# Rescheduling of block turnover in a fused graph-attention kernel: order of score, transpose and row-sum work, seeding of the running maximum, and choice of joined units

A Trainium2 kernel in raw Bass, reviewed for correctness before it was run.

## The reference

~~~python
import numpy as np
import jax
import jax.numpy as jnp
def _softmax(x, axis=-1):
    return jax.nn.softmax(x, axis=axis)
def _gelu(x):
    return jax.nn.gelu(x, approximate=True)
def _silu(x):
    return jax.nn.silu(x)
def _sigmoid(x):
    return jax.nn.sigmoid(x)
def _layernorm(x, axis=-1, eps=1e-05):
    m = jnp.mean(x, axis=axis, keepdims=True)
    v = jnp.var(x, axis=axis, keepdims=True)
    return (x - m) / jnp.sqrt(v + eps)
def _scatter_add(tgt, idx, src, axis=0):
    return tgt.at[idx].add(src)
def _segment_sum(src, seg, n):
    return jax.ops.segment_sum(src, seg, n)
kernel_name = 'mk_adj_preln_d1_adj_r2_1bc152'
def setup_inputs(seed: int=0):
    np.random.seed(seed)
    _w = jnp.asarray
    def _rec_inputs():
        import jax
        import jax.numpy as jnp
        _gk = jax.random.key(seed)
        x = -0.0002928 + 1 * jax.random.normal(jax.random.fold_in(_gk, 1), (4096, 256), jnp.float32)
        _w = (1.0 + jnp.arange(4096, dtype=jnp.float32)) ** (-0.5)
        _w = _w / _w.mean()
        _pij = jnp.clip(0.00195312 * _w[:, None] * _w[None, :], 0.0, 1.0)
        _a = jax.random.uniform(jax.random.fold_in(_gk, 2), (4096, 4096)) < _pij
        _a = jnp.logical_or(_a, jnp.swapaxes(_a, -1, -2))
        _a = jnp.logical_or(_a, jnp.eye(4096, dtype=bool))
        _af = _a.astype(jnp.float32)
        _af = _af * jax.random.uniform(jax.random.fold_in(_gk, 3), (4096, 4096), jnp.float32, 0.05, 5.41998)
        adj = _af
        return (x, adj)
    x, adj = _rec_inputs()
    def _L0_gnn_setup():
        import jax, jax.numpy as jnp
        import numpy as np
        N = 4096
        D = 256
        key = jax.random.key(seed)
        ks = jax.random.split(key, 6)
        s = 1.0 / np.sqrt(D)
        return {'x': jax.random.normal(ks[0], (N, D), jnp.float32), 'spatial_encoding': jax.random.normal(ks[1], (N, N), jnp.float32), 'edge_encoding': jax.random.normal(ks[2], (N, N), jnp.float32), 'Wq': jax.random.normal(ks[3], (D, D), jnp.float32) * s, 'bq': jnp.zeros((D,), jnp.float32), 'Wk': jax.random.normal(ks[4], (D, D), jnp.float32) * s, 'bk': jnp.zeros((D,), jnp.float32), 'Wv': jax.random.normal(ks[5], (D, D), jnp.float32) * s, 'bv': jnp.zeros((D,), jnp.float32)}
    _L0_gnn_all = _L0_gnn_setup()
    _L0_gnn_in = {k: v for k, v in _L0_gnn_all.items() if k in ('Wq', 'bq', 'Wk', 'bk', 'Wv', 'bv')}
    del _L0_gnn_all
    return {'x': x, 'adj': adj, 'L0_gnn_Wq': _L0_gnn_in['Wq'], 'L0_gnn_bq': _L0_gnn_in['bq'], 'L0_gnn_Wk': _L0_gnn_in['Wk'], 'L0_gnn_bk': _L0_gnn_in['bk'], 'L0_gnn_Wv': _L0_gnn_in['Wv'], 'L0_gnn_bv': _L0_gnn_in['bv']}
def reference(x, adj, L0_gnn_Wq, L0_gnn_bq, L0_gnn_Wk, L0_gnn_bk, L0_gnn_Wv, L0_gnn_bv):
    import jax
    import jax.numpy as jnp
    def _L0_gnn_ref(x, spatial_encoding, edge_encoding, Wq, bq, Wk, bk, Wv, bv):
        import jax, jax.numpy as jnp
        import numpy as np
        N = 4096
        D = 256
        q = x @ Wq.T + bq
        k = x @ Wk.T + bk
        v = x @ Wv.T + bv
        scale = 1.0 / jnp.sqrt(jnp.asarray(q.shape[-1], q.dtype))
        a = q @ k.T * scale + spatial_encoding + edge_encoding
        attn = jax.nn.softmax(a, axis=-1)
        return attn @ v
    h = jnp.maximum(_layernorm(x, axis=-1), 0.0)
    x = x + _L0_gnn_ref(h, adj, adj, L0_gnn_Wq, L0_gnn_bq, L0_gnn_Wk, L0_gnn_bk, L0_gnn_Wv, L0_gnn_bv)
    return x
_drawn_inputs = setup_inputs
def setup_inputs(seed=0):
    import zlib
    import numpy as np
    out = dict(_drawn_inputs(seed))
    spreads = {'L0_gnn_bq': (0.0, 0.71), 'L0_gnn_bk': (0.0, 0.8), 'L0_gnn_bv': (0.0, 0.1)}
    factors = {}
    for name, (base, spread) in spreads.items():
        noise = np.random.default_rng([zlib.crc32(name.encode()), seed]).standard_normal(out[name].shape)
        drawn = base * np.exp(spread * noise) if base else spread * noise
        out[name] = jnp.asarray(drawn.astype(out[name].dtype))
    for name, factor in factors.items():
        out[name] = (out[name] * factor).astype(out[name].dtype)
    return out
~~~

## The kernel before

This version passed the check below.

Parts that the change does not touch are left out, as marked.

~~~python
import concourse.bass as bass
from concourse import mybir
from contextlib import ExitStack
def graph_attention_kernel(nc, x_groups, adj_units, w_pack, b_pack, bv, out):
    f32 = mybir.dt.float32
    f32r = mybir.dt.float32r
    ALU = mybir.AluOpType
    ACT = mybir.ActivationFunctionType
    AX = mybir.AxisListType
    P = 128
    D = 256
    DB = D // P
    GROUPS, _, GT, _ = x_groups.shape
    TILES = GROUPS * GT
    BLOCKS, UNITS = adj_units.shape[0], adj_units.shape[1]
    QB = adj_units.shape[4]
    QS = QB // P
    KT = adj_units.shape[3]
    BANK = KT * QB
    STEPS = BLOCKS * UNITS
    LAG = UNITS + 5
    JOINED = (3, 7, 9, 11)
    SUM_UNITS = tuple(u for u in range(1, UNITS) if u + 1 not in JOINED)
    HOLD = (STEPS - 5,)
    WARM = 20
    Q1_GROUP = 3
    SPLIT_PARTS = 4
    PARTS = GROUPS + 1
    XB = 3
    RING = 24
    PB = 3
    FIRST = UNITS
    EPS = 1e-5
    QSCALE = 0.5 * float(D) ** -0.5
    WB = 2 * DB * D + DB * D
    VW = D + 2
    ctx = ExitStack()
    with ctx:
        def sb(name, shape, dt=f32, within=ctx):
            return within.enter_context(nc.sbuf_tensor(name, shape, dt))
        def sem(name):
            return ctx.enter_context(nc.semaphore(name))
        hT = sb("hT", [P, 2, DB, TILES * P], f32r)
        v = sb("v", [P, TILES, 2 * D], f32r)
        qhl = sb("qhl", [P, 2, 2, DB, QB], f32r)
        G = sb("G", [P, 2, DB, D], f32r)
        ident = sb("ident", [P, P])
        bv_rows = sb("bv_rows", [P, D])
        sums = sb("sums", [P, BANK])
        row_max = sb("row_max", [P, QS])
        row_shift = sb("row_shift", [P, QS])
        max_rows = sb("max_rows", [P, QS, P])
        m_row = sb("m_row", [P, QB])
        row_sum = sb("row_sum", [P, QS])
        row_terms = sb("row_terms", [P, TILES])
        query_bias = sb("query_bias", [P, DB])
        term_bias = sb("term_bias", [P, 1])
        inv_sum = sb("inv_sum", [P, QS])
        ring_a = sb("ring_a", [P, FIRST, BANK])
        with ExitStack() as early:
            wqk = sb("wqk", [P, 2, 2, DB, D], f32r, early)
# ... lines 62 to 83 left out
        ps = ctx.enter_context(nc.psum_tensor("ps", [P, 8, BANK], f32))
        S_BANK, E_BANK, O_BANK, A_BANK, X_BANK = 0, 2, 4, 6, 7
        HT_BANK, V_BANKS = 2, (4, 6)
# ... lines 87 to 89 left out
        bk_pair = bias_cols[:, DB:3 * DB].rearrange("p (k n) -> p k n", k=DB)
        def slot(s):
            n = s % RING
            return ring_a[:, n, :] if n < FIRST else ring_b[:, n - FIRST, :]
        def slot_tiles(s):
            return slot(s).rearrange("p (k q) -> p k q", k=KT)
        def rows(g):
            return x_third[:, :, :] if g % XB == 2 else x_pair[:, g % XB]
        def part_of(p):
            if p < 2:
                return 0, range(p * GT // 2, (p + 1) * GT // 2)
            return p - 1, range(GT)
        def v_bank(g, pair):
            return V_BANKS[0 if g == GROUPS - 1 else pair]
        def o_bank(b):
            return S_BANK if b == BLOCKS - 1 else O_BANK
        def to_gpsimd(w):
            return w // UNITS < BLOCKS - 1
        def sum_count(w):
            b, u = w // UNITS, w % UNITS
            return b * len(SUM_UNITS) + sum(n <= u for n in SUM_UNITS)
        def pair_count(w):
            b, u = w // UNITS, w % UNITS
            return b * len(JOINED) + sum(n <= u for n in JOINED)
        def direct_count(w):
            return (BLOCKS - 1) * len(JOINED) + w % UNITS + 1
        def due(s):
            return None if s in HOLD else s - LAG - sum(h < s for h in HOLD)
        def bank_tiles(n):
            return ps[:, n, :].rearrange("p (k q) -> p k q", k=KT)
        s_w = [sem(f"w{c}_loaded") for c in "qk"]
        s_wv = sem("wv_biases_loaded")
# ... lines 122 to 138 left out
        s_glo = sem("G_lo_written")
        s_bmm = sem("wq_bk_wk_bq_done")
        s_bqk = sem("bq_bk_done")
        s_term = sem("term_bias_written")
        s_uhi = sem("wq_bk_hi_written")
        s_ulo = sem("wq_bk_lo_written")
        s_stat = sem("bn_stats_done")
        s_mv = sem("mean_var_ready")
        s_ve = sem("var_eps_ready")
        s_rstd = sem("rstd_ready")
        s_mm = sem("minus_mean_ready")
        s_off = sem("offset_ready")
        s_norm = sem("x_normalized")
        s_norm2 = sem("two_x_tiles_normalized")
        s_vfull = sem("v_copied")
        s_ht = sem("h_transposed")
        s_hhi = sem("h_hi_written")
        s_hlo = sem("h_lo_written")
        s_vmm = sem("v_projected")
        s_vhi = sem("v_hi_written")
        s_vlo = sem("v_lo_written")
        s_qmm = sem("q_projected")
        s_qhi = sem("q_hi_written")
        s_qlo = sem("q_lo_written")
        s_score = sem("scores_done")
        s_add = sem("logits_written")
        s_acc = sem("running_max_written")
        s_cols = sem("key_halves_joined")
        s_turn = sem("max_turned")
        s_red = sem("row_max_reduced")
        s_shift = sem("row_max_shifted")
        s_rows = sem("row_max_spread")
        s_bcast = sem("row_max_broadcast")
        s_m = sem("row_max_in_rows")
        s_sub = sem("max_subtracted")
        s_exp = sem("exp_written")
        s_exp2 = sem("exp_in_slot")
        s_pair = sem("exp_added_to_slot")
        s_sum = sem("slot_summed")
        s_scols = sem("sums_joined")
        s_sturn = sem("sums_turned")
        s_sred = sem("row_sum_reduced")
        s_phi = sem("p_hi_written")
        s_plo = sem("p_lo_written")
        s_pv = sem("pv_done")
        s_inv = sem("inv_sum_ready")
        s_xb = sem("x_res_biased")
        s_fin = sem("result_ready")
        s_pv0 = sem("first_query_tile_done")
        s_mid = sem("high_sums_added")
        s_fin0 = sem("first_query_tile_ready")
        block = ctx.enter_context(nc.Block())
        @block.sync
        def _(sp):
            def load_adj(s):
                w = s - RING
                if w >= 0 and w % UNITS in JOINED:
                    sp.wait_ge(s_exp, w + 1)
                elif w >= 0:
                    sp.wait_ge(s_sum, sum_count(w if w % UNITS in SUM_UNITS else w + 1))
                sp.dma_start(slot(s), adj_units[s // UNITS, s % UNITS].rearrange("p k q -> p (k q)"))\
                    .then_inc(s_adj[s % RING], 16)
            def load_x(g):
                if g == 2:
                    sp.wait_ge(s_g, 1)
                if g >= XB:
                    sp.wait_ge(s_ht, DB * (g - XB + 2))
                sp.dma_start(rows(g), x_groups[g]).then_inc(s_x[g % XB], 16)
            def load_x_res(b):
                if b > 0:
                    sp.wait_ge(s_out, 16 * b)
                sp.dma_start(x_res[:, :, :], x_groups[b * QS // GT, :, b * QS % GT:b * QS % GT + QS])\
                    .then_inc(s_xr, 16)
            def store(b):
                sp.wait_ge(s_fin, b + 1)
                sp.dma_start(out[b], x_res[:, :, :]).then_inc(s_out, 16)
            for j in range(GT):
                if j == GT // 2:
                    sp.wait_ge(s_x0[0], 16)
# ... lines 218 to 234 left out
            for s in range(RING - 2, RING):
                load_adj(s)
            for s in range(RING, STEPS + UNITS):
                if s < STEPS:
                    load_adj(s)
                b, u = (s - RING) // UNITS, (s - RING) % UNITS
                if b >= 1 and u == 2:
                    store(b - 1)
                if u == 4:
# ... lines 244 to 246 left out
            for i in range(QS):
                sp.wait_ge((s_fin0, s_fin)[i], BLOCKS)
                sp.dma_start(out[BLOCKS - 1, :, i], x_res[:, i]).then_inc(s_out, 16)
            sp.wait_ge(s_out, 16 * (BLOCKS - 1 + QS))
        @block.gpsimd
        def _(pool):
# ... lines 253 to 294 left out
            def sum_slot(w):
                b, u = w // UNITS, w % UNITS
                if u == 1:
                    if b > 0:
                        pool.wait_ge(s_scols, b)
                    pool.wait_ge(s_exp2, w + 1 - pair_count(w))
                    nc.gpsimd.tensor_tensor(sums[:, :], slot(w - 1), slot(w), ALU.add).then_inc(s_sum, 1)
                    return
                if u in JOINED:
                    pool.wait_ge(s_pair, pair_count(w))
                else:
                    pool.wait_ge(s_exp2, w + 1 - pair_count(w))
                pool.wait_ge(s_sum, sum_count(w) - 1)
                nc.gpsimd.tensor_tensor(sums[:, :], sums[:, :], slot(w - 1 if u in JOINED else w), ALU.add)\
                    .then_inc(s_sum, 1)
            def sums_due(w):
                b, u = w // UNITS, w % UNITS
                if u == UNITS - 1:
                    return (w - 3, w - 2)
                if u == 1:
                    return (w - 3, w - 2)
                if u in (0, 2):
                    return ()
                return (w - 3,)
            pool.wait_ge(s_bv, 16)
            for w in range(STEPS):
                b, u = w // UNITS, w % UNITS
                subtract_max(w)
                for n in sums_due(w):
                    if n >= 0 and n % UNITS in SUM_UNITS and to_gpsimd(n):
                        sum_slot(n)
                if u == UNITS - 4:
# ... lines 327 to 330 left out
        def _(pe):
# ... lines 332 to 334 left out
            def transpose_h(p):
                g, tiles = part_of(p)
                if p != 1 and p < SPLIT_PARTS:
                    pe.wait_ge(s_norm2, max(p, 1))
                if p > 0:
# ... lines 340 to 346 left out
            def split_product(dst, lhs, rhs):
                n = 0
                for ib in range(DB):
                    for a, c in ((0, 0), (0, 1), (1, 0)):
                        last = nc.tensor.matmul(dst, lhs(a, ib), rhs(c, ib), start=(n == 0), stop=(n == 3 * DB - 1))
                        n += 1
                return last
            def multiply_weights():
                pe.wait_ge(s_nhi, 2)
                for a, c in ((0, 0), (0, 1), (1, 0)):
                    if (a, c) == (0, 1):
                        pe.wait_ge(s_nlo, 2)
                    for m in range(DB):
                        for ob in range(DB):
                            last = nc.tensor.matmul(ps[:, V_BANKS[1] + m, 0:D], wqk[:, 0, a, ob, m * P:(m + 1) * P],
                                                    wqk[:, 1, c, ob, :], start=(a + c + ob == 0),
                                                    stop=(a == 1 and ob == DB - 1))
                last.then_inc(s_g, 1)
            def multiply_biases():
# ... lines 366 to 394 left out
            def project_v(g, pair):
                if g > 0:
                    pe.wait_ge(s_vhi, 2 * g + pair if v_bank(g, pair) != V_BANKS[pair] else 2 * (g - 1) + pair + 1)
                for n in range(2):
                    t = GT * g + 2 * pair + n
# ... lines 400 to 402 left out
                last.then_inc(s_vmm, 1)
            def scores(s):
                b, u = s // UNITS, s % UNITS
                if u == 0:
                    pe.wait_ge(s_qlo, b + 1)
                if s >= 2:
                    pe.wait_ge(s_add, s - 1)
                for k in range(KT):
                    at = (KT * u + k) * P
# ... lines 412 to 414 left out
                last.then_inc(s_score, 1)
            def turn_max(b):
                pe.wait_ge(s_cols, b + 1)
                if b == 0:
                    pe.wait_ge(s_vhi, 2 * GROUPS - 2)
                if b + 1 < BLOCKS:
                    pe.wait_ge(s_qlo, b + 2)
                if b >= 2:
                    pe.wait_ge(s_sred, b - 1)
                for i in range(QS):
                    last = nc.tensor.transpose(ps[:, X_BANK, i * P:(i + 1) * P], max_rows[:, i, :],
                                               ident[:, :])
                last.then_inc(s_turn, 1)
            def spread_max(b):
                pe.wait_ge(s_rows, b + 1)
                for i in range(QS):
                    last = nc.tensor.transpose(ps[:, X_BANK, i * P:(i + 1) * P], max_rows[:, i, :], ident[:, :])
                last.then_inc(s_bcast, 1)
            def turn_sums(b):
                pe.wait_ge(s_scols, b + 1)
                pe.wait_ge(s_m, min(b + 2, BLOCKS))
                for i in range(QS):
                    last = nc.tensor.transpose(ps[:, X_BANK, i * P:(i + 1) * P], max_rows[:, i, :], ident[:, :])
                last.then_inc(s_sturn, 1)
            def weigh_values(w):
                b, u = w // UNITS, w % UNITS
                if w == 0:
                    pe.wait_ge(s_vlo, 2 * GROUPS)
                if u == 0 and b == BLOCKS - 1:
                    pe.wait_ge(s_add, STEPS)
                pe.wait_ge(s_plo, w + 1)
                for i in range(QS):
                    if u == 0 and 0 < b < BLOCKS - 1:
                        pe.wait_ge((s_fin0, s_fin)[i], b)
                    for k in range(KT):
                        n = KT * u + k
                        hi = p_hi[:, w % PB, k, i * P:(i + 1) * P]
                        lo = p_lo[:, w % PB, k, i * P:(i + 1) * P]
                        at = o_bank(b) + i
                        if n < TILES - 1:
                            nc.tensor.matmul(ps[:, at, :], hi, v[:, n, :], start=(n == 0), stop=False)
                        last = nc.tensor.matmul(ps[:, at, 0:D], lo, v[:, n, 0:D], start=False, stop=False)
                    if u == UNITS - 1:
                        last = nc.tensor.matmul(ps[:, at, :], hi, v[:, n, :], start=False, stop=True)
                    if u == UNITS - 1 and i == 0:
                        last.then_inc(s_pv0, 1)
                last.then_inc(s_pv, 1)
            multiply_weights()
            transpose_h(0)
            multiply_biases()
            pe.wait_ge(s_glo, 1)
            pe.wait_ge(s_hlo, 1)
            project_q(0)
            multiply_bias_pair()
            transpose_h(1)
            pe.wait_ge(s_ulo, 1)
            project_v(0, 0)
            scores(0)
            transpose_h(2)
            pe.wait_ge(s_term, 1)
            project_v(0, 1)
            scores(1)
            for g in range(1, GROUPS):
                if g + 1 < GROUPS:
                    transpose_h(g + 2)
                pe.wait_ge(s_hlo, g + 2)
                project_v(g, 0)
                scores(2 * g)
                if g == Q1_GROUP:
                    pe.wait_ge(s_vhi, 2 * g)
                    project_q(1)
                    scores(2 * g + 1)
                    pe.wait_ge(s_qlo, 2)
                    project_v(g, 1)
                elif g + 1 < GROUPS:
                    project_v(g, 1)
                    scores(2 * g + 1)
            scores(FIRST - 1)
            for s in range(FIRST, STEPS + LAG + len(HOLD)):
                b, u = s // UNITS, s % UNITS
                if s < STEPS:
                    scores(s)
                if s == FIRST:
                    project_v(GROUPS - 1, 1)
                if u == 0 and b <= BLOCKS:
                    turn_max(b - 1)
                if u == 1 and b <= BLOCKS:
                    spread_max(b - 1)
                if u == UNITS // 2 and b + 1 < BLOCKS:
                    project_q(b + 1)
                if s not in HOLD and due(s) >= 0:
                    if due(s) % UNITS == UNITS - 1 and due(s) < STEPS - 1:
                        turn_sums(due(s) // UNITS)
                    weigh_values(due(s))
            turn_sums(BLOCKS - 1)
        @block.scalar
        def _(act):
            for w in range(2):
                nc.scalar.dma_start(w_all[:, w * DB * D:(w + 1) * DB * D], w_pack[:, w * DB * D:(w + 1) * DB * D])\
                    .then_inc(s_w[w], 16)
            nc.scalar.dma_start(w_all[:, 2 * DB * D:], w_pack[:, 2 * DB * D:WB]).then_inc(s_wv, 16)
            nc.scalar.dma_start(bias_cols[:, :], b_pack).then_inc(s_bc, 16)
            for w in range(2):
                act.wait_ge(s_w[w], 16)
                nc.scalar.copy(wqk[:, w, 0], wqk_nat[:, w]).then_inc(s_nhi, 1)
            def h_hi(p):
                g, tiles = part_of(p)
                act.wait_ge(s_ht, DB * p + DB)
                nc.scalar.activation(hT[:, 0, :, (g * GT + tiles[0]) * P:(g * GT + tiles[-1] + 1) * P],
                                     ps[:, HT_BANK:HT_BANK + DB, tiles[0] * P:(tiles[-1] + 1) * P],
                                     ACT.Relu).then_inc(s_hhi, 1)
            def normalize(p):
                g, tiles = part_of(p)
                if 1 < p < SPLIT_PARTS:
                    tiles = tiles[GT // 2:]
                act.wait_ge(s_off, p + 1)
                for j in tiles:
                    last = nc.scalar.activation(rows(g)[:, j], rows(g)[:, j], ACT.Identity,
                                                bias=offset[:, g % XB, j:j + 1], scale=rstd[:, g % XB, j:j + 1])
                last.then_inc(s_norm, 1)
            def q_hi(b):
                act.wait_ge(s_qmm, b + 1)
                if b >= 2:
                    act.wait_ge(s_score, UNITS * (b - 1))
                for ob in range(DB):
                    nc.scalar.activation(qhl[:, b % 2, 0, ob, :], ps[:, X_BANK, ob * QB:(ob + 1) * QB], ACT.Identity,
                                         bias=query_bias[:, ob:ob + 1]).then_inc(s_qhi, 1)
            def v_hi(g, pair):
                act.wait_ge(s_vmm, 2 * g + pair + 1)
                if g > 0:
                    act.wait_ge(s_vlo, 2 * (g - 1) + pair + 1)
                t = GT * g + 2 * pair
                at = ps[:, v_bank(g, pair):v_bank(g, pair) + 2, :]
                nc.scalar.copy(v_full[:, pair], at[:, :, 0:D])
                nc.scalar.copy(v[:, t:t + 2, 0:D], at[:, :, 0:D])
                nc.scalar.activation(row_terms[:, t:t + 2], at[:, :, D], ACT.Identity, bias=term_bias[:, :],
                                     scale=QSCALE).then_inc(s_vhi, 1)
            act.wait_ge(s_wv, 16)
            nc.scalar.copy(wv_T[:, 0, :, 0:D], wv_nat).then_inc(s_whi, 1)
            act.wait_ge(s_g, 1)
            nc.scalar.mul(G[:, 0], ps[:, V_BANKS[1]:V_BANKS[1] + DB, 0:D], QSCALE).then_inc(s_ghi, 1)
            h_hi(0)
            act.wait_ge(s_bmm, 1)
            nc.scalar.mul(query_bias[:, :], ps[:, V_BANKS[0], 2 * DB:3 * DB], QSCALE)
            nc.scalar.copy(wv_T[:, 0, :, D:VW], ps[:, V_BANKS[0], 0:2 * DB].rearrange("p (i n) -> p i n", n=2))\
                .then_inc(s_uhi, 1)
            act.wait_ge(s_uhi, 1)
            normalize(1)
            q_hi(0)
            act.wait_ge(s_bqk, 1)
            nc.scalar.mul(term_bias[:, :], ps[:, V_BANKS[1], 0:1], QSCALE).then_inc(s_term, 1)
            h_hi(1)
            normalize(2)
            act.wait_ge(s_wlo, 1)
            act.wait_ge(s_term, 1)
            v_hi(0, 0)
            h_hi(2)
            v_hi(0, 1)
            normalize(3)
            for g in range(1, GROUPS):
                if g + 1 < GROUPS:
                    h_hi(g + 2)
                v_hi(g, 0)
                if g == Q1_GROUP:
                    q_hi(1)
                if g + 2 < GROUPS:
                    normalize(g + 3)
                v_hi(g, 1)
            def exponential(w):
                act.wait_ge(s_sub, w + 1)
                if w >= 2:
                    act.wait_ge(s_plo, w - 1)
                if w >= 2 and ((w - 2) % UNITS in JOINED or not to_gpsimd(w - 2)):
                    act.wait_ge(s_pair, pair_count(w - 2) if to_gpsimd(w - 2) else direct_count(w - 2))
                nc.scalar.activation(ps[:, E_BANK + w % 2, :], slot(w), ACT.Exp, scale=2.0).then_inc(s_exp, 1)
                if to_gpsimd(w) and w % UNITS not in JOINED:
                    act.wait_ge(s_exp, w + 1)
                    nc.scalar.activation(slot(w), slot(w), ACT.Exp, scale=2.0).then_inc(s_exp2, 1)
            def write_p_hi(w):
                act.wait_ge(s_exp, w + 1)
                if w >= PB:
                    act.wait_ge(s_pv, w - PB + 1)
                nc.scalar.copy(p_hi[:, w % PB], bank_tiles(E_BANK + w % 2)).then_inc(s_phi, 1)
            def keep_max(b):
                act.wait_ge(s_bcast, b + 1)
                if b > 0:
                    act.wait_ge(s_sub, UNITS * b)
                nc.scalar.copy(m_row[:, :], ps[:, X_BANK, 0:QB]).then_inc(s_m, 1)
            for s in range(FIRST, STEPS + LAG + len(HOLD)):
                b, u = s // UNITS, s % UNITS
                if s not in HOLD and 0 <= due(s) + 1 < STEPS:
                    write_p_hi(due(s) + 1)
                if u == 1 and b <= BLOCKS:
                    keep_max(b - 1)
                if s not in HOLD and 0 <= due(s) + 2 < STEPS:
                    exponential(due(s) + 2)
                if u == UNITS // 2 and b + 1 < BLOCKS:
                    q_hi(b + 1)
        @block.vector
        def _(dve):
            def tile_stats(g, j):
                if g == 0:
                    dve.wait_ge(s_x0[j], 16)
                elif j == 0:
                    dve.wait_ge(s_mv, g + 1)
                    dve.wait_ge(s_x[g % XB], 16 * (g // XB + (1 if g % XB else 0)))
                nc.vector.bn_stats(stats[:, j], rows(g)[:, j]).then_inc(s_stat, 1)
            def part_stats(p):
                g, tiles = part_of(p)
                dve.wait_ge(s_stat, GT * g + tiles[-1] + 1)
                for j in tiles:
                    last = nc.vector.bn_aggr(mean_var[:, g % XB, j], stats[:, j])
                last.then_inc(s_mv, 1)
            def normalize(p):
                g, tiles = part_of(p)
                dve.wait_ge(s_rstd, p + 1)
                for j in tiles[:GT // 2]:
                    last = nc.vector.tensor_scalar(rows(g)[:, j], rows(g)[:, j], mean_var[:, g % XB, j, 0:1],
                                                   rstd[:, g % XB, j:j + 1], ALU.subtract, ALU.mult)
                last.then_inc(s_norm2, 1)
            def h_lo(p):
                g, tiles = part_of(p)
                dve.wait_ge(s_hhi, p + 1)
                hi, lo = (hT[:, a, :, (g * GT + tiles[0]) * P:(g * GT + tiles[-1] + 1) * P] for a in range(2))
                nc.vector.scalar_tensor_tensor(lo, ps[:, HT_BANK:HT_BANK + DB, tiles[0] * P:(tiles[-1] + 1) * P], 0.0,
                                               hi.bitcast(f32), ALU.max, ALU.subtract).then_inc(s_hlo, 1)
            def q_lo(b):
                dve.wait_ge(s_qhi, DB * b + DB)
                for ob in range(DB):
                    last = nc.vector.scalar_tensor_tensor(qhl[:, b % 2, 1, ob, :],
                                                          ps[:, X_BANK, ob * QB:(ob + 1) * QB],
                                                          query_bias[:, ob:ob + 1], qhl[:, b % 2, 0, ob, :].bitcast(f32),
                                                          ALU.add, ALU.subtract)
                last.then_inc(s_qlo, 1)
            def add_adj(s):
                dve.wait_ge(s_score, s + 1)
                dve.wait_ge(s_adj[s % RING], 16 * (s // RING + 1))
                nc.vector.tensor_tensor(slot(s), ps[:, S_BANK + s % 2, :], slot(s), ALU.add).then_inc(s_add, 1)
            def running_max(s):
                b, u = s // UNITS, s % UNITS
                if u == 0:
                    return
                dve.wait_ge(s_add, s + 1)
                kept = sums[:, :] if b == 0 else ps[:, A_BANK, :]
                first = slot(s - 1) if u == 1 else kept
                if u < UNITS - 1:
                    nc.vector.tensor_tensor(kept, first, slot(s), ALU.max)
                    return
                if b > 0:
                    dve.wait_ge(s_bcast, b)
                if b > 1:
                    dve.wait_ge(s_sturn, b - 1)
                kept_half, new_half = (a.rearrange("p (k i n) -> p k i n", k=KT, i=QS) for a in (kept, slot(s)))
                rows_max = max_rows[:, :, :]
                nc.vector.tensor_tensor(rows_max, kept_half[:, 0], new_half[:, 0], ALU.max).then_inc(s_acc, 1)
                dve.wait_ge(s_acc, 2 * b + 1)
                nc.vector.tensor_tensor(rows_max, kept_half[:, 1], rows_max, ALU.max).then_inc(s_acc, 1)
                dve.wait_ge(s_acc, 2 * b + 2)
                nc.vector.tensor_tensor(rows_max, rows_max, new_half[:, 1], ALU.max).then_inc(s_cols, 1)
            def reduce_max(b):
                dve.wait_ge(s_turn, b + 1)
                nc.vector.tensor_reduce(out=row_max[:, :], in_=ps[:, X_BANK, 0:QB].rearrange("p (i k) -> p i k", i=QS),
                                        axis=AX.X, op=ALU.max).then_inc(s_red, 1)
                term = row_terms[:, QS * b:QS * b + QS]
                dve.wait_ge(s_red, b + 1)
                nc.vector.tensor_tensor(row_shift[:, :], row_max[:, :], term, ALU.add).then_inc(s_shift, 1)
                dve.wait_ge(s_shift, b + 1)
                wide = [a.rearrange("p (i one) -> p i one", one=1).broadcast_to([P, QS, P])
                        for a in (row_shift[:, :], term)]
                nc.vector.tensor_tensor(max_rows[:, :, :], wide[0], wide[1], ALU.subtract).then_inc(s_rows, 1)
            def write_p_lo(w):
                dve.wait_ge(s_phi, w + 1)
                e = bank_tiles(E_BANK + w % 2)
                nc.vector.tensor_tensor(p_lo[:, w % PB], e, p_hi[:, w % PB].bitcast(f32), ALU.subtract)\
                    .then_inc(s_plo, 1)
                if not to_gpsimd(w):
                    sum_directly(w)
                elif w % UNITS in JOINED:
                    dve.wait_ge(s_exp2, w - pair_count(w) + 1)
                    nc.vector.tensor_tensor(slot(w - 1), ps[:, E_BANK + w % 2, :], slot(w - 1), ALU.add)\
                        .then_inc(s_pair, 1)
            def sum_directly(w):
                e = ps[:, E_BANK + w % 2, :]
                if w % UNITS == 0:
                    dve.wait_ge(s_scols, BLOCKS - 1)
                    nc.vector.tensor_copy(sums[:, :], e).then_inc(s_pair, 1)
                else:
                    dve.wait_ge(s_pair, direct_count(w) - 1)
                    nc.vector.tensor_tensor(sums[:, :], e, sums[:, :], ALU.add).then_inc(s_pair, 1)
            def join_sums(b):
                if b < BLOCKS - 1:
                    dve.wait_ge(s_sum, sum_count(UNITS * b + UNITS - 1))
                    dve.wait_ge(s_bcast, b + 2)
                else:
                    dve.wait_ge(s_pair, direct_count(STEPS - 1))
                    dve.wait_ge(s_sturn, b)
                halves = sums[:, :].rearrange("p (k i n) -> p k i n", k=KT, i=QS)
                nc.vector.tensor_tensor(max_rows[:, :, :], halves[:, 0], halves[:, 1], ALU.add).then_inc(s_scols, 1)
            def reduce_sums(b):
                dve.wait_ge(s_sturn, b + 1)
                nc.vector.tensor_reduce(out=row_sum[:, :],
# ... lines 716 to 748 left out
                                           G[:, 0].bitcast(f32), ALU.mult, ALU.subtract).then_inc(s_glo, 1)
            h_lo(0)
            for j in range(GT):
                tile_stats(1, j)
            part_stats(2)
            dve.wait_ge(s_uhi, 1)
            nc.vector.tensor_tensor(wv_T[:, 1, :, D:VW], ps[:, V_BANKS[0], 0:2 * DB].rearrange("p (i n) -> p i n", n=2),
                                    wv_T[:, 0, :, D:VW].bitcast(f32), ALU.subtract).then_inc(s_ulo, 1)
            q_lo(0)
            h_lo(1)
            normalize(2)
            for j in range(GT):
                tile_stats(2, j)
            part_stats(3)
            h_lo(2)
            normalize(3)
            add_adj(0)
            for j in range(GT):
                tile_stats(3, j)
            part_stats(4)
            for g in range(1, GROUPS):
                if g + 1 < GROUPS:
                    h_lo(g + 2)
                add_adj(2 * g - 1)
                if g + XB < GROUPS:
                    for j in range(GT):
                        tile_stats(g + XB, j)
                running_max(2 * g - 1)
                if g + XB < GROUPS:
                    part_stats(g + XB + 1)
                if g == Q1_GROUP:
                    q_lo(1)
                add_adj(2 * g)
                running_max(2 * g)
            add_adj(FIRST - 1)
            for s in range(FIRST, STEPS + LAG + len(HOLD) + 1):
                b, u = s // UNITS, s % UNITS
                if s not in HOLD and 0 < due(s) < STEPS and due(s) % UNITS == 0:
                    finish(due(s) // UNITS - 1)
                if s not in HOLD and 0 <= due(s) < STEPS - 1 and due(s) % UNITS == UNITS - 1:
                    join_sums(due(s) // UNITS)
                if s - 1 < STEPS:
                    running_max(s - 1)
                if u == 1 and b <= BLOCKS:
                    reduce_max(b - 1)
                if s not in HOLD and 0 <= due(s) + 1 < STEPS:
                    write_p_lo(due(s) + 1)
                if s not in HOLD and 0 <= due(s) < STEPS - 1 and due(s) % UNITS == UNITS - 1:
                    reduce_sums(due(s) // UNITS)
                if s < STEPS:
                    add_adj(s)
                if u == UNITS // 2 and b + 1 < BLOCKS:
                    q_lo(b + 1)
            join_sums(BLOCKS - 1)
            reduce_sums(BLOCKS - 1)
            finish(BLOCKS - 1)
def kernel(**inputs):
    import numpy as np
    import concourse.bacc as bacc
    from concourse.bass_utils import run_bass_kernel_spmd
    P, QB, KT, GT = 128, 256, 2, 4
    x = np.asarray(inputs["x"])
    adj = np.asarray(inputs["adj"])
    n, d = x.shape
    wq, wk, wv = (np.asarray(inputs[f"L0_gnn_W{c}"]) for c in "qkv")
    bq, bk, bv = (np.asarray(inputs[f"L0_gnn_b{c}"]) for c in "qkv")
    def halves(a):
        return a.reshape(d // P, P, -1).transpose(1, 0, 2).reshape(P, -1)
    pad = np.zeros((P, d // P, 2), np.float32)
    pad[:, :, 0] = bk.reshape(d // P, P).T
    arrays = {
        "in_x": np.ascontiguousarray(x.reshape(-1, GT, P, d).transpose(0, 2, 1, 3)),
        "in_adj": np.ascontiguousarray(
            adj.reshape(n // QB, QB, n // (KT * P), KT, P).transpose(0, 2, 4, 3, 1)),
        "in_w": np.ascontiguousarray(np.concatenate(
            [halves(wq), halves(wk), halves(wv.T)], axis=1)),
        "in_b": np.ascontiguousarray(np.concatenate([bq.reshape(d // P, P).T, pad.reshape(P, -1)], axis=1)),
        "in_bv": np.ascontiguousarray(bv),
    }
    nc = bacc.Bacc("TRN2", target_bir_lowering=False, num_devices=1)
    args = [nc.dram_tensor(k, a.shape, mybir.dt.from_np(a.dtype), kind="ExternalInput").ap()
            for k, a in arrays.items()]
    out = nc.dram_tensor("out", [n // QB, P, QB // P, d], mybir.dt.float32, kind="ExternalOutput").ap()
    graph_attention_kernel(nc, *args, out)
    result = run_bass_kernel_spmd(nc, [arrays], core_ids=[0])
    return result.results[0]["out"].transpose(0, 2, 1, 3).reshape(n, d)
~~~

## The change

The change shortens the stalls around the boundary between query blocks. The tensor engine issues one score unit early before it opens a new block. It turns the row sums between the two query tiles of the closing unit, and it turns the maxima after the value products. The scalar engine seeds the running maximum in PSUM, so from block 1 on the vector engine's first maximum of a block, too, combines one PSUM and one SBUF operand. The vector engine writes the low part of P before it joins the sums and adds adjacency before it reduces them, and only two units per block are joined instead of four.

~~~diff
--- before.py
+++ after.py
@@ -18,9 +18,9 @@
     KT = adj_units.shape[3]
     BANK = KT * QB
     STEPS = BLOCKS * UNITS
     LAG = UNITS + 5
-    JOINED = (3, 7, 9, 11)
+    JOINED = (6, 11)
     SUM_UNITS = tuple(u for u in range(1, UNITS) if u + 1 not in JOINED)
     HOLD = (STEPS - 5,)
     WARM = 20
     Q1_GROUP = 3
@@ -174,8 +174,9 @@
         s_exp = sem("exp_written")
         s_exp2 = sem("exp_in_slot")
         s_pair = sem("exp_added_to_slot")
         s_sum = sem("slot_summed")
+        s_seed = sem("running_max_begun")
         s_scols = sem("sums_joined")
         s_sturn = sem("sums_turned")
         s_sred = sem("row_sum_reduced")
         s_phi = sem("p_hi_written")
@@ -457,8 +458,10 @@
                     if u == UNITS - 1:
                         last = nc.tensor.matmul(ps[:, at, :], hi, v[:, n, :], start=False, stop=True)
                     if u == UNITS - 1 and i == 0:
                         last.then_inc(s_pv0, 1)
+                        if b < BLOCKS - 1:
+                            turn_sums(b)
                 last.then_inc(s_pv, 1)
             multiply_weights()
             transpose_h(0)
             multiply_biases()
@@ -489,24 +492,26 @@
                 elif g + 1 < GROUPS:
                     project_v(g, 1)
                     scores(2 * g + 1)
             scores(FIRST - 1)
+            def opens_block(s):
+                return s not in HOLD and due(s) > 0 and due(s) % UNITS == 0
             for s in range(FIRST, STEPS + LAG + len(HOLD)):
                 b, u = s // UNITS, s % UNITS
-                if s < STEPS:
+                if s < STEPS and not opens_block(s - 1):
                     scores(s)
+                if s + 1 < STEPS and opens_block(s):
+                    scores(s + 1)
                 if s == FIRST:
                     project_v(GROUPS - 1, 1)
-                if u == 0 and b <= BLOCKS:
-                    turn_max(b - 1)
                 if u == 1 and b <= BLOCKS:
                     spread_max(b - 1)
                 if u == UNITS // 2 and b + 1 < BLOCKS:
                     project_q(b + 1)
                 if s not in HOLD and due(s) >= 0:
-                    if due(s) % UNITS == UNITS - 1 and due(s) < STEPS - 1:
-                        turn_sums(due(s) // UNITS)
                     weigh_values(due(s))
+                if u == 0 and b <= BLOCKS:
+                    turn_max(b - 1)
             turn_sums(BLOCKS - 1)
         @block.scalar
         def _(act):
             for w in range(2):
@@ -599,14 +604,20 @@
                 act.wait_ge(s_bcast, b + 1)
                 if b > 0:
                     act.wait_ge(s_sub, UNITS * b)
                 nc.scalar.copy(m_row[:, :], ps[:, X_BANK, 0:QB]).then_inc(s_m, 1)
+            def seed_max(b):
+                act.wait_ge(s_add, UNITS * b + 1)
+                act.wait_ge(s_cols, b)
+                nc.scalar.copy(ps[:, A_BANK, :], slot(UNITS * b)).then_inc(s_seed, 1)
             for s in range(FIRST, STEPS + LAG + len(HOLD)):
                 b, u = s // UNITS, s % UNITS
                 if s not in HOLD and 0 <= due(s) + 1 < STEPS:
                     write_p_hi(due(s) + 1)
                 if u == 1 and b <= BLOCKS:
                     keep_max(b - 1)
+                if u == 1 and b < BLOCKS:
+                    seed_max(b)
                 if s not in HOLD and 0 <= due(s) + 2 < STEPS:
                     exponential(due(s) + 2)
                 if u == UNITS // 2 and b + 1 < BLOCKS:
                     q_hi(b + 1)
@@ -655,9 +666,11 @@
                 if u == 0:
                     return
                 dve.wait_ge(s_add, s + 1)
                 kept = sums[:, :] if b == 0 else ps[:, A_BANK, :]
-                first = slot(s - 1) if u == 1 else kept
+                first = slot(s - 1) if s == 1 else kept
+                if u == 1 and b > 0:
+                    dve.wait_ge(s_seed, b)
                 if u < UNITS - 1:
                     nc.vector.tensor_tensor(kept, first, slot(s), ALU.max)
                     return
                 if b > 0:
@@ -784,20 +797,21 @@
             for s in range(FIRST, STEPS + LAG + len(HOLD) + 1):
                 b, u = s // UNITS, s % UNITS
                 if s not in HOLD and 0 < due(s) < STEPS and due(s) % UNITS == 0:
                     finish(due(s) // UNITS - 1)
-                if s not in HOLD and 0 <= due(s) < STEPS - 1 and due(s) % UNITS == UNITS - 1:
-                    join_sums(due(s) // UNITS)
                 if s - 1 < STEPS:
                     running_max(s - 1)
                 if u == 1 and b <= BLOCKS:
                     reduce_max(b - 1)
                 if s not in HOLD and 0 <= due(s) + 1 < STEPS:
                     write_p_lo(due(s) + 1)
-                if s not in HOLD and 0 <= due(s) < STEPS - 1 and due(s) % UNITS == UNITS - 1:
-                    reduce_sums(due(s) // UNITS)
+                closing = s not in HOLD and 0 <= due(s) < STEPS - 1 and due(s) % UNITS == UNITS - 1
+                if closing:
+                    join_sums(due(s) // UNITS)
                 if s < STEPS:
                     add_adj(s)
+                if closing:
+                    reduce_sums(due(s) // UNITS)
                 if u == UNITS // 2 and b + 1 < BLOCKS:
                     q_lo(b + 1)
             join_sums(BLOCKS - 1)
             reduce_sums(BLOCKS - 1)
~~~

## The check

The check is the build for the chip, then a run in the instruction-level simulator with its race detector on. The run must end, and the outputs must be finite and agree with the reference within bounds. The ways it can end:

A. it passes
B. a data race: two accesses to the same memory (SBUF, PSUM or DRAM) that nothing orders, a PSUM bank conflict among them
C. a semaphore race: a wait that different increments can meet, or an increment or clear that is not ordered with a wait and can change what the wait sees
D. deadlock or hang: instructions wait on each other for ever, whether the build finds the cycle, the simulator stops, or the run times out
E. NaN or inf turns up in an output or on the way
F. wrong values: finite, but they differ from the reference by more than the check allows
G. a read of memory that was never written or still holds another tile's data, or an access out of bounds
H. the build refuses the kernel: no space, an operand or instruction that the hardware rules do not allow, or a check of the builder such as low-precision accumulation
I. the chip stops the program with an error

## The review, before the run

Sizes: BLOCKS = UNITS = 16, STEPS = 256, LAG = 21, HOLD = (251,), RING = 24. So `due(s)` is s − 21 up to s = 250 and s − 22 from s = 252.

**Joined units (6, 11).** SUM_UNITS drops 5 and 10.
- `sums_due` still visits units 1 to 15 in order.
- `pair_count`, `sum_count` and the `s_exp2` wait `w - pair_count(w) + 1` count correctly.
- Slots 5 and 10 are freed by the sums of 6 and 11, which `load_adj` covers through `w + 1`.
- `direct_count` starts from 30, which matches two pairs in each of 15 blocks.

**Seeded maximum.** `seed_max(b)` writes A_BANK.
- `act.wait_ge(s_cols, b)` covers the last DVE read of the previous block's maximum. `s_add` covers the slot it copies.
- DVE then waits `s_seed >= b` before its first max. There are 15 increments, for b = 1 to 15.
- The later in-place subtract in that slot follows through the chain s_seed, s_cols, s_turn, s_rows, s_bcast, s_m.
- Bank 6 was last used by the V projection of group 6, which ACT itself read earlier.

**Early scores.** `opens_block` is true at s = 37, 53, …, 245. `scores(s + 1)` is issued there once and skipped on the next trip. Its wait needs `add_adj(s - 1)`, which DVE issues on trip s − 1. This is safe.

**X_BANK and max_rows.** The order remains turn_max, spread_max, turn_sums, project_q. The waits, among them those on s_qlo, s_sred, s_rows and s_m, still separate each write from the previous read. In `weigh_values`, `last` is reassigned for i = 1 after the inner `turn_sums(b)`, so `s_pv` still lands on the final matmul.

**DVE order on the closing trip.** This deserves the least trust. `join_sums` used to come first in the trip. It now follows `write_p_lo(due(s) + 1)`.

For blocks 0 to 13, that call handles unit 0 of a block summed on GPSIMD. It does not touch `sums`, so the swap is harmless. At s = 36, for example, `write_p_lo(16)` needs `write_p_hi(16)`, which needs `s_exp >= 17` and `s_pv >= 14`. Then `join_sums(0)`, `add_adj(36)` and `reduce_sums(0)` each find their producer issued.

Block 14 differs. It closes at due = 239, which is s = 261.
- On that trip DVE first runs `write_p_lo(240)`.
- `to_gpsimd(240)` is false, because 240 // 16 = 15, so it calls `sum_directly(240)`.
- There 240 % 16 = 0, so DVE executes `dve.wait_ge(s_scols, BLOCKS - 1)`, a wait for 15.
- `s_scols` is incremented only by `join_sums`. The joins of blocks 0 to 13 have brought it to 14.
- The fifteenth increment is in `join_sums(14)`, now later in the same DVE stream, on the same trip.

DVE therefore waits for an instruction behind itself. The wait is logically right, since the last block's sums must not overwrite `sums` before block 14 is joined. The old order satisfied it by joining first.

The stall spreads. PE, inside `weigh_values(239)`, reaches `turn_sums(14)` and waits for `s_scols >= 15`. `s_pv` stops, `finish(14)` is never reached, and SP waits for stores that cannot start. No other engine can supply the missing increment.

Nothing earlier appears to break: the new PSUM writer is ordered on both sides and each semaphore touched has one ordered producer. The arithmetic is unchanged apart from how exponentials are grouped into sums, so tolerance is not a concern. Shapes and dtypes are ordinary fp32 copies and maxima.

A 2%, B 2%, C 1%, D 93%, E 0.5%, F 0.5%, G 0.5%, H 0.3%, I 0.2%

Forecast: D

## The result

The version deadlocked.

~~~text
DeadlockException: Deadlock detected!
simulate(): machine quiescent with 11 timeline(s) still parked — deadlock:
  core 0 I-10284: parked on SemWait { wait: SyncWait { sync_type: semaphore, id: 185, ant_name: Some("exp_added_to_slot"), wait_mode: sem_ge_imm, wait_value: Some(31), wait_reg: None }, receive_overhead_ns: 8 }
  core 0 I-10286: parked on DeviceAcquire { device: Engine { engine: Activation, component: WAIT_STAGE }, role: OTHER, parts: DeviceParts { mask: 65535, mode: 0 } }
  core 0 I-12792: parked on SemWait { wait: SyncWait { sync_type: semaphore, id: 188, ant_name: Some("sums_joined"), wait_mode: sem_ge_imm, wait_value: Some(15), wait_reg: None }, receive_overhead_ns: 7 }
  core 0 I-12794: parked on DeviceAcquire { device: Engine { engine: DVE, component: WAIT_STAGE }, role: OTHER, parts: DeviceParts { mask: 65535, mode: 0 } }
  core 0 I-12888: parked on DeviceAcquire { device: Engine { engine: Pool, component: WAIT_STAGE }, role: OTHER, parts: DeviceParts { mask: 65535, mode: 0 } }
  core 0 I-1637: parked on SemWait { wait: SyncWait { sync_type: semaphore, id: 136, ant_name: Some("x_res_loaded"), wait_mode: sem_ge_imm, wait_value: Some(256), wait_reg: None }, receive_overhead_ns: 35 }
  core 0 I-1638: parked on DeviceAcquire { device: Engine { engine: Pool, component: WAIT_STAGE }, role: OTHER, parts: DeviceParts { mask: 65535, mode: 0 } }
  core 0 I-1639: parked on DeviceAcquire { device: Engine { engine: Pool, component: WAIT_STAGE }, role: OTHER, parts: DeviceParts { mask: 65535, mode: 0 } }
  core 0 I-1640: parked on DeviceAcquire { device: Engine { engine: Pool, component: WAIT_STAGE }, role: OTHER, parts: DeviceParts { mask: 65535, mode: 0 } }
  core 0 I-622: parked on SemWait { wait: SyncWait { sync_type: semaphore, id: 196, ant_name: Some("result_ready"), wait_mode: sem_ge_imm, wait_value: Some(15), wait_reg: None }, receive_overhead_ns: 0 }
  core 0 I-7922: parked on SemWait { wait: SyncWait { sync_type: semaphore, id: 188, ant_name: Some("sums_joined"), wait_mode: sem_ge_imm, wait_value: Some(15), wait_reg: None }, receive_overhead_ns: 12 }
  Core 0: DVE waits for an instruction of its own.
  Core 0: DVE is stuck at I-12792 (TensorCopy, kernel.py:713): sums_joined (Sem188) is 14 and must be >= 15. DVE I-12795 (TensorTensor, kernel.py:725) would add 1, but comes 2 instructions after this wait, on the same engine; 1 more instruction would add to it.
[cut]
~~~

## The repair

A later version passed the same check. Against the failing version:

~~~diff
--- before.py
+++ after.py
@@ -796,22 +796,24 @@
             add_adj(FIRST - 1)
             for s in range(FIRST, STEPS + LAG + len(HOLD) + 1):
                 b, u = s // UNITS, s % UNITS
                 if s not in HOLD and 0 < due(s) < STEPS and due(s) % UNITS == 0:
                     finish(due(s) // UNITS - 1)
                 if s - 1 < STEPS:
                     running_max(s - 1)
                 if u == 1 and b <= BLOCKS:
                     reduce_max(b - 1)
+                closing = s not in HOLD and 0 <= due(s) < STEPS - 1 and due(s) % UNITS == UNITS - 1
+                if closing and not to_gpsimd(due(s) + 1):
+                    join_sums(due(s) // UNITS)
                 if s not in HOLD and 0 <= due(s) + 1 < STEPS:
                     write_p_lo(due(s) + 1)
-                closing = s not in HOLD and 0 <= due(s) < STEPS - 1 and due(s) % UNITS == UNITS - 1
-                if closing:
+                if closing and to_gpsimd(due(s) + 1):
                     join_sums(due(s) // UNITS)
                 if s < STEPS:
                     add_adj(s)
                 if closing:
                     reduce_sums(due(s) // UNITS)
                 if u == UNITS // 2 and b + 1 < BLOCKS:
                     q_lo(b + 1)
             join_sums(BLOCKS - 1)
             reduce_sums(BLOCKS - 1)
~~~

## Why

**The lines.** In the closing trip the changed DVE loop runs these in this order:

- `write_p_lo(due(s) + 1)`
- `join_sums(due(s) // UNITS)`
- `add_adj(s)`, while `s < STEPS`
- `reduce_sums(due(s) // UNITS)`

Before the change, `join_sums` stood ahead of `running_max` and `write_p_lo`.

**Why most blocks survive.** `write_p_lo(w)` calls `sum_directly(w)` only when `to_gpsimd(w)` is false, that is, for the last block. When blocks 0 to 13 close, the next unit still belongs to a block summed on GPSIMD. `write_p_lo` then does not touch `sums`, and the new order is harmless.

**The trip that fails.** Block 14 closes at unit 14 · 16 + 15 = 239. HOLD contains 251, so `due(261)` = 261 − 21 − 1 = 239. DVE calls `write_p_lo(240)`, and 240 // 16 = 15 makes `to_gpsimd(240)` false. Since 240 % 16 = 0, `sum_directly` runs `dve.wait_ge(s_scols, BLOCKS - 1)`, a wait for 15.

`s_scols` is incremented only in `join_sums`. Blocks 0 to 13 have brought it to 14. In code order the waiter comes first, the `tensor_copy` into `sums`. The holder of the fifteenth increment, `join_sums(14)`, comes after it in the same DVE stream. DVE therefore waits for an instruction behind itself.

The tool says the same: `sums_joined (Sem188) is 14 and must be >= 15`, stuck at a TensorCopy, with a DVE TensorTensor that "comes 2 instructions after this wait, on the same engine".

**The other parked waits are consequences.**

- The wait on `sums_joined` for 15 outside DVE fits `turn_sums(14)`, which PE reaches inside `weigh_values(239)`.
- `exp_added_to_slot` at 31 fits ACT in `exponential(242)`. It waits for `direct_count(240)` = 15 · 2 + 0 + 1 = 31, the increment of the blocked copy.
- `result_ready` at 15 fits `store(14)` on SP, which needs `finish(14)`.
- `x_res_loaded` at 256 is the sixteenth load. `load_x_res(15)` waits for the store of block 14.

**The repair.** It computes `closing` earlier and adds `if closing and not to_gpsimd(due(s) + 1): join_sums(...)` ahead of `write_p_lo`. Only block 14 takes that branch. Its join now precedes the wait that needs it. The other blocks keep the late join through the second condition, `closing and to_gpsimd(due(s) + 1)`.

This cures the fault. The wait on `s_scols` stays, so the copy still cannot overwrite `sums` before block 14 has been joined. Dropping or lowering that wait in the failing order would have let the copy into `sums` issue ahead of the join's read of block 14's sums (not run).

**Lines with no part in it.** The passing version still has:

- `JOINED = (6, 11)`
- `seed_max`
- `opens_block`
- the late `turn_max`
- `turn_sums` inside `weigh_values`
- `add_adj` ahead of `reduce_sums`

None of them needed a change. PE's wait in `turn_sums` is a victim, not a cause.

**Not settled.** All 11 parked timelines are shown, but the tool's text is cut after its account of the DVE wait, and the six `DeviceAcquire` lines were not traced one by one. No timing is shown, so whether the reordering gained anything is open.

## On a chip

It would hang on a chip too (not run). The wait and both remaining increments of `s_scols`, in `join_sums(14)` and `join_sums(15)`, are in one DVE stream, and the Trainium skill's page "PSUM — Partial Sum Buffer" gives the VectorE queue as strict FIFO, so the increment behind the wait can never come. Its page "Debugging Trainium Hangs" lists an unsatisfiable set of semaphore waits as a cause of a hang.

## The review in hindsight

The review was right in letter and place. The deciding step was to refuse one answer for all blocks. After finding the swap harmless for blocks 0 to 13, it asked where the callee of the statement that the moved one now follows changes its behaviour.

`to_gpsimd(240)` being false led to `sum_directly(240)`, its wait for 15, and a count of 14 from the joins of blocks 0 to 13. The trip s = 261 was worked out with the HOLD offset included, and the tool's 14 and 15 match.

Its account of the spread also fits the message for PE and SP. It did not list ACT, whose wait for `exp_added_to_slot` at 31 depends on the same blocked copy. That gap does not bear on the cause. The places it declared safe (the seed, the early scores, the order on X_BANK, the joined units) are unchanged in the version that passed.

## What to carry to other kernels

When a statement moves within one engine's stream, list every semaphore it increments and look for waits on them in the statements it now follows, inside the helpers they call as well. Do this again for each branch of those helpers, above all for the trip where a first or last block takes another path. Here 14 of the 15 closing trips were safe in the new order, and the last one made the engine wait for itself. Put the producer ahead of the wait on that path and leave the wait in place when it protects a buffer.
